# A change to a kernel

A Trainium2 kernel in raw Bass. Each change is traced through the code before it is run; then its result is given, and at the end why.

## The inputs

From the reference program:

~~~python
kernel_name = 'mk_flamingo_gated_d1_seqx_r4_f5d297'
~~~

The reference program's inputs, by name, type and shape:

~~~text
x: float32 [4, 512, 512]
ctx_512: float32 [4, 512, 128]
g_xattn: float32 [1]
g_ffn: float32 [1]
L0_xattn_W: float32 [1, 256]
L0_xattn_b: float32 [1]
L0_ffn_w1: float32 [1408, 512]
L0_ffn_w2: float32 [1408, 512]
L0_ffn_w3: float32 [512, 1408]
~~~

## The kernel

This version passes the check below. Parts that the changes do not touch are left out, as marked.

~~~python
import math
from contextlib import ExitStack
import concourse.bass as bass
from concourse import mybir
ALU = mybir.AluOpType
ACT = mybir.ActivationFunctionType
F32 = mybir.dt.float32
F16 = mybir.dt.float16
AX_X = mybir.AxisListType.X
P = 128
BANK = 512
LN_EPS = 1e-5
# ... lines 13 to 17 left out
def flamingo_gated_ffn(nc, x, ctx_in, g_xattn, g_ffn, W, b, w1, w2, w3, out):
# ... lines 19 to 38 left out
    XQ = 4
    XT = 8
    GATES = 4
    HS = 4
    HQ = 3
    HT = 4
    OUTS = 3
    BY_DVE = T - 2
    HGROUPS = [(0, 2), (2, 4), (4, 6), (6, 8), (8, 10), (10, 12), (12, 14), (14, 15), (15, 16)]
    SGROUPS = [(0, 1), (1, 2), (2, 4), (4, 8), (8, 12), (12, 16)]
    SGROUP = [n for n, (lo, hi) in enumerate(SGROUPS) for _ in range(lo, hi)]
    MGROUPS = [(0, 4), (4, 8), (8, 12), (12, 16)]
    MGROUP = [n for n, (lo, hi) in enumerate(MGROUPS) for _ in range(lo, hi)]
    HGROUP = [n for n, (lo, hi) in enumerate(HGROUPS) for _ in range(lo, hi)]
    AFFINE_ACT = [3, 4, 6]
    AFFINE_DVE = [7]
    W3_FACTOR = 1.0 / QMAX * HUGE
    PIECES = [[(0, 3), (3, 6), (6, 9), (9, 11)], [(0, 3), (3, 6), (6, 9), (9, 11)],
              [(0, 1), (1, 2), (2, 3), (3, 4)]]
    ABS_ACT = [[(0, 0, 3), (1, 5, 6), (2, 6, 8), (3, 10, 11)], [(1, 3, 6), (2, 6, 9), (3, 9, 11)], [(0, 0, 1), (1, 1, 2), (3, 3, 4)]]
    ABS_DVE = [[(1, 3, 5), (2, 8, 9), (3, 9, 10)], [(0, 0, 3)], [(2, 2, 3)]]
    NABS = 8
    GROUPS = [(j, min(j + 2, KH)) for j in range(0, KH, 2)]
    NG = len(GROUPS)
# ... lines 63 to 73 stand in the diff
    HALF = D // 2
    OUT_DVE = [[], [0, 5]]
    OUT_ACT = [[], [1, 2, 3, 4]]
    def affines(units, n):
        return len([i for i in range(n) if UNIT[i] in units])
    def count(lists, w, last):
        return sum(len(lists[i]) for i in range(w)) + len([g for g in lists[w] if g <= last])
    es = ExitStack()
    with es:
        def sb(name, shape, dt=F32):
            return es.enter_context(nc.sbuf_tensor(name, shape, dt))
        def sem(name):
            return es.enter_context(nc.semaphore(name))
        ident16 = sb("ident16", [P, P], F16)
        ident32 = sb("ident32", [P, P])
        ones = sb("ones", [P, P])
        minus_half = sb("minus_half", [P, 4])
        spread = sb("spread", [P, 5])
        g_cols = spread[:, 0:2]
        w_cols = spread[:, 3:5]
        b_quarter = sb("b_quarter", [P, 1])
        t_cols = sb("t_cols", [P, 2])
        t03 = sb("t03", [P, 1])
        t03_neg = sb("t03_neg", [P, 1])
# ... lines 98 to 120 left out
        w1q = w3q[:, :, :].rearrange("p r h -> p (r h)")[:, 0:(KH - RAW) * D].rearrange("p (t d) -> p t d", d=D)
# ... lines 122 to 162 left out
        ps = es.enter_context(nc.psum_tensor("ps", [P, 8 * BANK], F32))
# ... lines 164 to 207 left out
        w_q_pool = sem("w_q_pool")
# ... lines 209 to 211 left out
        rows_ps = sem("rows_ps")
        rows_act = sem("rows_act")
        rows_dve = sem("rows_dve")
# ... lines 215 to 266 left out
        def _(sp):
            def load_x(i):
                sp.dma_start(c_all[:, i, 0:D], x_t[i]).then_inc(x_in[i], 16)
# ... lines 270 to 272 left out
            def load_ctx(n):
                if n == B - 1:
                    sp.wait_ge(w_q_pool, count(CONV_POOL, 2, 0))
                sp.dma_start(ctx_sb[n], ctx_t[n]).then_inc(ctx_ld[n], 16)
# ... lines 277 to 282 left out
            def turn_w3(r):
                sp.wait_ge(w3_clip, r + 1)
                sp.dma_start_transpose(w3T[:, r, :, :], w3q[:, r, :]).then_inc(w3_in[r], 16)
            def turn_x(i):
                sp.wait_ge(xq_done, i + 1)
                if i >= XT:
                    sp.wait_ge(up_ps, i - XT + 1)
                sp.dma_start_transpose(xqT[:, i % XT, :, :], xq[:, i % XQ, :]).then_inc(xT_in[i % XQ], 16)
            def turn_h(t):
# ... lines 292 to 302 left out
            def store(t):
                sp.wait_ge(out_done[t % OUTS], t // OUTS + 1)
                sp.dma_start(out_t[t], out_ring[:, t % OUTS, :]).then_inc(out_st[t % OUTS], 16)
# ... lines 306 to 310 left out
            load_ctx(0)
            load_x(0)
            load_w(0, 0)
            load_w(0, 1)
            load_w(0, 2)
            load_w(0, 3)
            load_x(1)
            load_ctx(1)
            load_w(1, 0)
            load_w(1, 1)
            load_w(1, 2)
            load_w(1, 3)
            load_x(2)
            load_x(3)
            load_w(2, 0)
            load_w(2, 1)
            load_w(2, 2)
            load_w(2, 3)
            load_x(4)
            load_x(5)
            load_w_wide()
            load_ctx(2)
            load_x(6)
            load_x(7)
# ... lines 335 to 389 stand in the diff
            turn_h(15)
            store(11)
            store(12)
            store(13)
            store(14)
            store_half(0)
            store_half(1)
            for s in range(OUTS):
                sp.wait_ge(out_st[s], 16 * (len(range(s, T, OUTS)) + ((T - 1) % OUTS == s)))
        @block.gpsimd
        def _(pool):
            g = nc.gpsimd
            chain = [0]
            def link(ins):
                chain[0] += 1
                ins.then_inc(smalls_p, 1)
                pool.wait_ge(smalls_p, chain[0])
            g.memset(ones[:, :], 1.0).then_inc(consts, 1)
            link(g.memset(ident32[:, :], 0.0))
            g.affine_select(out=ident32[:, :], in_=ident32[:, :], compare_op=ALU.not_equal, fill=1.0,
                            base=0, pattern=[[-1, P]], channel_multiplier=1).then_inc(consts, 1)
            link(g.memset(ident16[:, :], 0.0))
            g.affine_select(out=ident16[:, :], in_=ident16[:, :], compare_op=ALU.not_equal, fill=1.0,
                            base=0, pattern=[[-1, P]], channel_multiplier=1).then_inc(consts, 1)
# ... lines 414 to 416 left out
            def hidden_floors():
                pool.wait_ge(wT_ps, NG)
                g.memset(hid[:, :, H:H + 1], H_FLOOR)
                g.memset(hid[:, :, H + 1:H + 2], H_EPS).then_inc(floors, 1)
# ... lines 421 to 430 left out
            def mean_x(n):
                lo, hi = MGROUPS[n]
                c = slice(lo, hi)
                pool.wait_ge(stats1, hi)
                pool.wait_ge(th_negs, n + 1)
                g.tensor_tensor(x1_mean[:, c], ln1[:, c, 0], th_neg[:, c], ALU.subtract).then_inc(x_means, 1)
            def affine_x(i):
                pool.wait_ge(icepts, UNIT[i] + 1)
                g.tensor_scalar(c_all[:, i, 0:D], c_all[:, i, 0:D], slope[:, i:i + 1], icept[:, i:i + 1], ALU.mult,
                                ALU.add).then_inc(affine_pool, 1)
            def step_x(u):
                lo, hi = UNITS[u]
                c = slice(lo, hi)
                pool.wait_ge(x_sq_done, hi)
                pool.wait_ge(x_topped, u + 1)
                link(g.tensor_tensor(rnorm[:, c], x1_sq[:, c], minus_half[:, 0:hi - lo], ALU.pow))
                g.tensor_tensor(x_step[:, 0, c], x_top[:, c], rnorm[:, c], ALU.mult).then_inc(x_stepped, 1)
            def dequant_gate(u):
                lo, hi = UNITS[u]
                pool.wait_ge(w_factored, 1)
                pool.wait_ge(x_stepped, u + 1)
                g.tensor_scalar(deq[:, 0, lo:hi], x_step[:, 0, lo:hi], w_deq[:, 0, :], None, ALU.mult).then_inc(dequants, 1)
            def dequant_up(u):
                lo, hi = UNITS[u]
                pool.wait_ge(w_factored, 2)
                pool.wait_ge(x_stepped, u + 1)
                g.tensor_scalar(deq[:, 1, lo:hi], x_step[:, 0, lo:hi], w_deq[:, 1, :], None,
                                ALU.mult).then_inc(dequant_up_0, 1)
            def dequant_x(u):
                lo, hi = UNITS[u]
                pool.wait_ge(w_factored, 2)
                pool.wait_ge(x_stepped, u + 1)
                g.tensor_tensor(deq[:, :, lo:hi], x_step[:, :, lo:hi].broadcast_to([P, 2, hi - lo]),
                                w_deq[:, :, :].broadcast_to([P, 2, hi - lo]), ALU.mult).then_inc(dequants, 1)
            def quant_x(i):
# ... lines 466 to 472 left out
            def add_mean(i):
                pool.wait_ge(xq_done, i + 1)
                pool.wait_ge(x_sq_done, i + 1)
                pool.wait_ge(x_topped, UNIT[i] + 1)
                pool.wait_ge(x_means, MGROUP[i] + 1)
                g.tensor_scalar(c_all[:, i, 0:D], c_all[:, i, 0:D], x1_mean[:, i:i + 1], 1.0, ALU.add,
                                ALU.mult).then_inc(x1_done, 1)
            def conv_rows(u):
                lo, hi = ROWS[u]
                pool.wait_ge(w_scaled, 1)
                g.tensor_scalar(w1q[:, lo - RAW:hi - RAW, :], raw[0][:, lo:hi, :], w_scale[:, 0:1], 1.0, ALU.mult,
                                ALU.mult).then_inc(w1_q, 1)
            def conv_w(w, n):
# ... lines 486 to 493 left out
            def ctx_product(n):
# ... lines 495 to 500 left out
                g.tensor_tensor(ctx_w[:, :, :, :], ctx_sb[n].rearrange("p (u t) d -> p u t d", u=1).broadcast_to([P, 2, TB, DC]),
                                w_wide[:, :, :].rearrange("p u (t d) -> p u t d", t=1).broadcast_to([P, 2, TB, DC]),
                                ALU.mult).then_inc(ctx_times_w, 1)
            def quant_h(t):
                pool.wait_ge(h_scaled, t + 1)
                if t == 0:
                    pool.wait_ge(ct_ps, PRODUCTS)
                if t >= HQ:
                    pool.wait_ge(hT_in[t % HQ], 16 * (t // HQ))
                g.tensor_scalar(hq[:, t % HQ, :], hid[:, t % HS, 0:H], h_scale[:, t:t + 1], QMAX * TINY, ALU.mult,
                                ALU.mult).then_inc(hq_done, 1)
            def dequant_h(n):
                lo, hi = HGROUPS[n]
                c = slice(lo, hi)
                pool.wait_ge(h_sq_done, hi)
                pool.wait_ge(h_topped, hi)
                if n == 0:
                    pool.wait_ge(w_factored, 3)
                link(g.tensor_tensor(h_r[:, c], h_sq[:, c], minus_half[:, 0:hi - lo], ALU.pow))
                link(g.tensor_tensor(h_step[:, c], h_top[:, c], h_r[:, c], ALU.mult))
                g.tensor_scalar(h_deq[:, c], h_step[:, c], w3_deq[:, 0:1], None, ALU.mult).then_inc(h_deq_done, 1)
            def add_x(t):
                pool.wait_ge(y_out, t + 1)
                o = out_ring[:, t % OUTS, :]
# ... lines 525 to 628 stand in the diff
            def sum_w(w, k):
                piece, lo, hi = ABS_ACT[w][k]
                n = sum(len(a) for a in ABS_ACT[:w]) + k
                if n >= 2:
                    act.wait_ge(w_abs_act, n - 1)
                act.wait_ge(w_in[w][piece], 16)
                v = raw[w][:, lo:hi, :]
                j = junk[:, n % 2, 0:(hi - lo) * v.shape[2]].rearrange("p (t d) -> p t d", t=hi - lo)
                s.activation(j, v, ACT.Abs, accum_out=w_abs[:, w, k:k + 1]).then_inc(w_abs_act, 1)
            def evac_w(w, n):
                act.wait_ge(wT_ps, n + 1)
                dst, src = transposed_w(w, n)
                s.activation(dst, src, ACT.Sign).then_inc(wT_act, 1)
            def evac_rows(t):
                act.wait_ge(w_scaled, 1)
                act.wait_ge(rows_ps, t + 1)
                s.activation(w1T[:, :, t * P:(t + 1) * P], ps_rows[t % 6].rearrange("p (k c) -> p k c", k=KD), ACT.Copy,
                             scale=w_scale[:, 0:1]).then_inc(rows_act, 1)
            def conv_w(w, n):
                act.wait_ge(w_scaled, w + 1)
                lo, hi = GROUPS[n]
                s.activation(w2q[:, lo:hi, :], raw[w][:, lo:hi, :], ACT.Copy, scale=w_scale[:, w:w + 1]).then_inc(w_q_act, 1)
            def store_sj(n):
                act.wait_ge(scores_sb, n + 1)
                act.dma_start(sj_rows[n].rearrange("(p t) -> p t", p=P),
                              s_half[:, n, 1, :]).then_inc(sj_stored[n - PRODUCTS], 16)
            def ctx_out(n):
                act.wait_ge(ct_ps, n + 1)
                s.activation(ctxT[:, n % OUTS, :], ps_y[1], ACT.Copy).then_inc(ct_sb[n], 1)
            def th_neg_x(n):
                lo, hi = MGROUPS[n]
                if n == 0:
                    act.wait_ge(t_ready, 1)
                act.wait_ge(tanh_done, hi)
                s.activation(th_neg[:, lo:hi], th_sum[:, lo:hi], ACT.Identity, bias=t03_all[:, 0:1],
                             scale=t03_neg[:, 0:1]).then_inc(th_negs, 1)
            def affine_x(i):
                act.wait_ge(slopes, SGROUP[i] + 1)
                act.wait_ge(icepts, UNIT[i] + 1)
                s.activation(c_all[:, i, 0:D], c_all[:, i, 0:D], ACT.Identity, bias=icept[:, i:i + 1],
                             scale=slope[:, i:i + 1]).then_inc(affine_act, 1)
# ... lines 670 to 673 left out
            def score(i):
# ... lines 675 to 690 left out
            def square_x(i):
# ... lines 692 to 698 left out
            def evac_x(i):
                act.wait_ge(xT_ps, i + 1)
                s.activation(xqT[:, i % XT, :, :], ps_x16[:, 0:D].rearrange("p (k c) -> p k c", k=KD),
                             ACT.Copy).then_inc(xT_sb, 1)
            def silu(t):
                act.wait_ge(dequants, UNIT[t] + 1)
                if t >= GATES:
                    act.wait_ge(h_done, t - GATES + 1)
                act.wait_ge(gate_ps, t + 1)
                s.activation(gate[:, t % GATES, :], ps_gate[:, 0:H], ACT.Silu,
                             scale=deq[:, 0, t:t + 1]).then_inc(silu_done, 1)
            def square_h(t):
# ... lines 711 to 716 left out
                    act.wait_ge(floors, 1)
                s.activation(junk[:, t % 2, 0:H + 2], hid[:, t % HS, 0:H + 2], ACT.Square, scale=H_SQUARE,
                             accum_out=h_sq[:, t:t + 1]).then_inc(h_sq_done, 1)
            def finish(t):
                act.wait_ge(h_deq_done, HGROUP[t] + 1)
                act.wait_ge(x_means, MGROUP[t] + 1)
                if t >= OUTS:
                    act.wait_ge(out_st[t % OUTS], 16 * (t // OUTS))
                elif t == 2:
                    act.wait_ge(s_summed, 1)
                act.wait_ge(y_ps, t + 1)
                s.activation(out_ring[:, t % OUTS, :], ps_y[t % 2], ACT.Identity, bias=x1_mean[:, t:t + 1],
                             scale=h_deq[:, t:t + 1]).then_inc(y_out, 1)
            for lo, src in [(0, W), (2 * DC, g_xattn.rearrange("(o a) -> o a", o=1)),
                            (2 * DC + 1, g_ffn.rearrange("(o a) -> o a", o=1)),
                            (2 * DC + 2, b.rearrange("(o a) -> o a", o=1))]:
                act.dma_start(row[0:1, lo:lo + src.shape[1]], src).then_inc(row_in, 16)
            act.wait_ge(consts, 1)
            s.activation(junk_x[:, 1, 0:1], ones[:, 0:1], ACT.Silu).then_inc(gates_th, 1)
            def gates():
                act.wait_ge(spread_sb, 1)
                act.wait_ge(gates_th, 1)
                s.activation(t_cols[:, :], g_cols, ACT.Tanh).then_inc(gates_th, 1)
            ctx_out(0)
# ... lines 741 to 855 stand in the diff
            v = nc.vector
            chain = [0]
            def link(ins):
                chain[0] += 1
                ins.then_inc(smalls_v, 1)
                dve.wait_ge(smalls_v, chain[0])
            def spread_out():
                dve.wait_ge(spread_ps, 1)
                v.tensor_scalar(b_quarter[:, :], ps_y[0][:, 2:3], 0.25, None, ALU.mult)
                v.tensor_copy(spread[:, :], ps_y[0][:, 0:5]).then_inc(spread_sb, 1)
            def gate_factors():
                dve.wait_ge(gates_th, 2)
                v.tensor_scalar(t03[:, :], t_cols[:, 0:1], 0.3, None, ALU.mult)
                v.tensor_scalar(t03_neg[:, :], t_cols[:, 0:1], -0.3 / N, None, ALU.mult)
                v.tensor_scalar(t03_all[:, :], t_cols[:, 0:1], -0.3, None, ALU.mult)
                v.tensor_scalar(t04[:, :], t_cols[:, 0:1], 0.4, None, ALU.mult).then_inc(t_ready, 1)
            def ctx_out(n):
                dve.wait_ge(ct_ps, n + 1)
                v.tensor_copy(ctxT[:, n % OUTS, :], ps_y[1]).then_inc(ct_sb[n], 1)
            def half_scores(n):
                dve.wait_ge(spread_sb, 1)
                dve.wait_ge(scores_ps, n + 1)
                at = SCORES + 2 * TB * n
                v.tensor_scalar(s_half[:, n, :, :],
                                ps_y[0][:, at:at + 2 * TB].rearrange("p (t u) -> p u t", u=2), 0.5, b_quarter[:, 0:1],
                                ALU.mult, ALU.add).then_inc(scores_sb, 1)
            def sum_scores(n):
                dve.wait_ge(ctx_times_w, n - PRODUCTS + 1)
                v.tensor_reduce(out=s_sums[:, n, :, :], in_=ctx_w[:, :, :, :], axis=AX_X, op=ALU.add).then_inc(s_summed, 1)
                dve.wait_ge(s_summed, n - PRODUCTS + 1)
                v.tensor_scalar(s_half[:, n, :, :], s_sums[:, n, :, :], 0.5, b_quarter[:, 0:1], ALU.mult, ALU.add).then_inc(scores_sb, 1)
            def stats_x(u):
# ... lines 888 to 894 left out
            def intercept(u):
# ... lines 896 to 904 left out
            def affine_x(i):
                dve.wait_ge(slopes, SGROUP[i] + 1)
                dve.wait_ge(icepts, UNIT[i] + 1)
                v.tensor_scalar(c_all[:, i, 0:D], c_all[:, i, 0:D], slope[:, i:i + 1], icept[:, i:i + 1], ALU.mult,
                                ALU.add).then_inc(affine_dve, 1)
            def make_x(u):
# ... lines 911 to 920 left out
            def max_x(u):
# ... lines 922 to 929 left out
            def sum_w(w, k):
                piece, lo, hi = ABS_DVE[w][k]
                dve.wait_ge(w_in[w][piece], 16)
                rows = raw[w][:, lo:hi, :].rearrange("p t d -> p (t d)")
                at = len(ABS_ACT[w]) + k
                v.tensor_reduce(out=w_abs[:, w, at:at + 1], in_=rows, axis=AX_X, op=ALU.add,
                                apply_absolute_value=True).then_inc(w_abs_dve, 1)
            def scale_w(w):
# ... lines 938 to 944 left out
            def weight_factor(w):
                dve.wait_ge(w_scaled, w + 1)
                if w == 2:
                    v.tensor_scalar(w3_deq[:, 0:1], w_step[:, 2:3], t_cols[:, 1:2], W3_FACTOR, ALU.mult,
                                    ALU.mult).then_inc(w_factored, 1)
                else:
                    v.tensor_scalar(w_deq[:, w, :], w_step[:, w:w + 1], (HUGE if w == 0 else 1.0) / QMAX, None, ALU.mult).then_inc(w_factored, 1)
            def conv_w(w, n):
# ... lines 953 to 959 left out
            def evac_w(w, n):
                dve.wait_ge(wT_ps, n + 1)
                dst, src = transposed_w(w, n)
                v.tensor_scalar(dst, src, -TINY, HUGE, ALU.max, ALU.mult).then_inc(wT_dve, 1)
            def evac_rows(u):
                lo, hi = ROWS[u]
                dve.wait_ge(w_scaled, 1)
                dve.wait_ge(rows_ps, u + 1)
                if u < RAW:
# ... lines 969 to 973 left out
            def clip_w1(c):
                lo, hi = CLIPS[c]
                if rows_by(ROWS_ACT, hi):
                    dve.wait_ge(rows_act, rows_by(ROWS_ACT, hi))
                if rows_by(ROWS_DVE, hi):
                    dve.wait_ge(rows_dve, rows_by(ROWS_DVE, hi))
                v.tensor_scalar(w1T[:, :, lo * P:hi * P], w1T[:, :, lo * P:hi * P], TINY, -TINY, ALU.min,
                                ALU.max).then_inc(w1_clip, 1)
            def clip_w3(r):
                if r in CONV_DVE[2]:
                    dve.wait_ge(w_q_dve, count(CONV_DVE, 2, r))
                else:
                    dve.wait_ge(w_q_pool, count(CONV_POOL, 2, r))
                v.tensor_scalar(w3q[:, r, :], w3q[:, r, :], TINY, -TINY, ALU.min, ALU.max).then_inc(w3_clip, 1)
            def hidden(t):
# ... lines 989 to 999 left out
            def max_h(t):
# ... lines 1001 to 1006 left out
                v.reciprocal(h_scale[:, t:t + 1], h_top[:, t:t + 1]).then_inc(h_scaled, 1)
            def add_x(t):
                dve.wait_ge(y_out, t + 1)
                o = out_ring[:, t % OUTS, :]
                v.tensor_tensor(o, o, c_all[:, t, 0:D], ALU.add).then_inc(out_done[t % OUTS], 1)
            def quant_last():
                t = T - 1
                dve.wait_ge(h_scaled, t + 1)
                dve.wait_ge(hT_in[t % HQ], 16 * (t // HQ))
                v.tensor_scalar(hq[:, t % HQ, :], hid[:, t % HS, 0:H], h_scale[:, t:t + 1], QMAX * TINY, ALU.mult,
                                ALU.mult).then_inc(hq_last, 1)
            def finish(t):
                dve.wait_ge(out_st[t % OUTS], 16 * (t // OUTS))
                dve.wait_ge(h_deq_done, HGROUP[t] + 1)
                dve.wait_ge(x1_done, t - BY_DVE + 1)
                dve.wait_ge(y_ps, t + 1)
                v.scalar_tensor_tensor(out=out_ring[:, t % OUTS, :], in0=ps_y[t % 2], scalar=h_deq[:, t:t + 1],
                                       in1=c_all[:, t, 0:D], op0=ALU.mult, op1=ALU.add).then_inc(out_done[t % OUTS], 1)
            def finish_half(n):
                t = T - 1
                c = slice(n * HALF, (n + 1) * HALF)
                dve.wait_ge(out_st[t % OUTS], 16 * (t // OUTS))
                dve.wait_ge(h_deq_done, HGROUP[t] + 1)
                dve.wait_ge(x1_done, t - BY_DVE + 1)
                dve.wait_ge(y_ps, t + 1 + n)
# ... lines 1032 to 1070 stand in the diff
            stats_x(4)
# ... lines 1072 to 1136 stand in the diff
            hidden(15)
            max_h(15)
            add_x(11)
            quant_last()
            add_x(12)
            add_x(13)
            finish(14)
            finish_half(0)
            finish_half(1)
        @block.tensor
        def _(pe):
            m = nc.tensor
            def spread_row():
                pe.wait_ge(row_in, 64)
                m.matmul(ps_y[0][:, 0:3], ones[0:1, :], row[0:1, 2 * DC:2 * DC + 3], start=True, stop=True)
                m.matmul(ps_y[0][:, 3:4], row[0:1, 0:DC], ones[0:1, 0:1], start=True, stop=True)
                m.matmul(ps_y[0][:, 4:5], row[0:1, DC:2 * DC], ones[0:1, 0:1], start=True, stop=True).then_inc(spread_ps, 1)
            def spare_left(by, n):
                pe.wait_ge({"spread": spread_sb, "scores": scores_sb, "sums": w_summed, "x": xT_sb}[by], n)
            def turn_ctx(n):
                pe.wait_ge(ctx_ld[n], 16)
                if n == 1:
                    pe.wait_ge(tanh_done, TB)
                for k in range(TB):
                    last = m.transpose(ps_y[1][:, k * P:(k + 1) * P], ctx_sb[n][:, k, :], ident32[:, :])
                last.then_inc(ct_ps, 1)
            def scores(n, by, last_n):
# ... lines 1164 to 1176 left out
            def turn_x(i, by, last_n):
                pe.wait_ge(xq_done, i + 1)
                spare_left(by, last_n)
                for k in range(KD):
                    last = m.transpose(ps_x16[:, k * P:(k + 1) * P], xq[:, i % XQ, k * P:(k + 1) * P], ident16[:, :])
                last.then_inc(xT_ps, 1)
            def sum_w(w, by, last_n):
                spare_left(by, last_n)
                pe.wait_ge(w_abs_act, sum(len(a) for a in ABS_ACT[:w + 1]))
                pe.wait_ge(w_abs_dve, sum(len(a) for a in ABS_DVE[:w + 1]))
                n = len(ABS_ACT[w]) + len(ABS_DVE[w])
                m.matmul(ps_y[0][:, SUMS + w * NABS:SUMS + w * NABS + n], ones[:, :], w_abs[:, w, 0:n], start=True,
                         stop=True).then_inc(w_sum_ps, 1)
# ... lines 1190 to 1194 left out
            def rows_left(t):
                if rows_by(ROWS_ACT, t + 1):
                    pe.wait_ge(rows_act, rows_by(ROWS_ACT, t + 1))
                if rows_by(ROWS_DVE, t + 1):
                    pe.wait_ge(rows_dve, rows_by(ROWS_DVE, t + 1))
            def turn_rows(u):
                lo, hi = ROWS[u]
                if u < RAW:
# ... lines 1203 to 1205 left out
                else:
                    pe.wait_ge(w1_q, u - RAW + 1)
                if u >= 6:
                    rows_left(u - 6)
                for k in range(KD):
                    for t in range(lo, hi):
                        if u < RAW:
                            last = m.transpose(ps_rows[u % 6][:, k * P:(k + 1) * P], raw[0][:, t, k * P:(k + 1) * P],
                                               ident32[:, :])
                        else:
                            at = (2 * k + t - lo) * P
                            last = m.transpose(ps_rows[u % 6].bitcast(F16)[:, at:at + P],
                                               w1q[:, t - RAW, k * P:(k + 1) * P], ident16[:, :])
                last.then_inc(rows_ps, 1)
            def turn_w(w, n):
                lo, hi = GROUPS[n]
                k = w * NG + n
                if n < 3:
                    rows_left([3, 4, 5][n])
                else:
                    w_left(w, n - 3)
                if n in CONV_DVE[w]:
                    pe.wait_ge(w_q_dve, count(CONV_DVE, w, n))
                elif n in CONV_ACT[w]:
                    pe.wait_ge(w_q_act, count(CONV_ACT, w, n))
                else:
                    pe.wait_ge(w_q_pool, count(CONV_POOL, w, n))
                at = 0
                for d in range(KD):
                    for t in range(lo, hi):
                        last = m.transpose(ps_w16[k % 3][:, at:at + P], w2q[:, t, d * P:(d + 1) * P], ident16[:, :])
                        at += P
                last.then_inc(wT_ps, 1)
            def product(i, w, bank, done):
                if i >= BY_PE:
                    pe.wait_ge(xT_in[i % XQ], 16 * ((i - BY_PE) // XQ + 1))
                else:
                    pe.wait_ge(xT_sb, i + 1)
# ... lines 1244 to 1250 stand in the diff
                    for k in range(KD):
                        last = m.matmul(bank[:, lo:hi], xqT[:, i % XT, k, :], wT[w][:, k, lo:hi], start=(k == 0),
                                        stop=(k == KD - 1))
                last.then_inc(done, 1)
            def gate_product(t):
                if t >= 1:
                    pe.wait_ge(silu_done, t)
                product(t, 0, ps_gate, gate_ps)
            def up_product(t):
                if t == 0:
                    w_left(1, NG - 1)
                else:
                    pe.wait_ge(h_done, t)
                product(t, 1, ps_up, up_ps)
            def last_product(t):
                if t == 0:
                    pe.wait_ge(w_scaled, 3)
                    for r in range(KD):
                        pe.wait_ge(w3_in[r], 16)
                    pe.wait_ge(scores_sb, PRODUCTS)
                    pe.wait_ge(xT_sb, BY_PE)
                elif t == 1:
                    pe.wait_ge(sj_sb, PRODUCTS - len(DIRECT))
                else:
                    pe.wait_ge(y_out, t - 1)
                pe.wait_ge(hT_in[t % HQ], 16 * (t // HQ + 1))
                if t == T - 1:
                    pe.wait_ge(silu_done, T)
                    for n in range(2):
                        for k in range(KH):
                            last = m.matmul(ps_last[n], hqT[:, t % HT, k, :],
                                            w3T[:, n * KD // 2:(n + 1) * KD // 2, k, :], start=(k == 0), stop=(k == KH - 1))
                        last.then_inc(y_ps, 1)
                    return
                for k in range(KH):
                    last = m.matmul(ps_y[t % 2], hqT[:, t % HT, k, :], w3T[:, :, k, :], start=(k == 0), stop=(k == KH - 1))
                last.then_inc(y_ps, 1)
            pe.wait_ge(consts, 3)
            turn_ctx(0)
            spread_row()
            scores(0, "spread", 1)
            spread_scores(0)
# ... lines 1293 to 1310 stand in the diff
            turn_w(1, 3)
# ... lines 1312 to 1318 stand in the diff
            up_product(1)
            gate_product(2)
            up_product(2)
            gate_product(3)
            up_product(3)
            gate_product(4)
            up_product(4)
            gate_product(5)
            up_product(5)
# ... lines 1328 to 1361 stand in the diff
            last_product(14)
            last_product(15)
_INS = ['x', 'ctx_512', 'g_xattn', 'g_ffn', 'L0_xattn_W', 'L0_xattn_b', 'L0_ffn_w1', 'L0_ffn_w2', 'L0_ffn_w3']
_OUTS = [((4, 512, 512), 'float32')]
def kernel(**inputs):
    import numpy as _np
    import concourse.bacc as _bacc
    from concourse import mybir as _mybir
    from concourse.bass_utils import run_bass_kernel_spmd as _run
    nc = _bacc.Bacc("TRN2", target_bir_lowering=False, num_devices=1)
    arrays, args = {}, []
    for name in _INS:
        a = _np.ascontiguousarray(inputs[name])
        arrays[f"in_{name}_dram"] = a
        args.append(nc.dram_tensor(f"in_{name}_dram", a.shape, _mybir.dt.from_np(a.dtype), kind="ExternalInput").ap())
    for i, (shape, dtype) in enumerate(_OUTS):
        dt = _mybir.dt.from_np(_np.dtype(dtype))
        args.append(nc.dram_tensor(f"out_{i}_dram", shape, dt, kind="ExternalOutput").ap())
    flamingo_gated_ffn(nc, *args)
    r = _run(nc, [arrays], core_ids=[0])
    return r.results[0]["out_0_dram"]
~~~

## The check

Each version is built for the chip and then run in the instruction-level simulator with its race detector on. The run must end, and the outputs must be finite and agree with the reference within bounds. A version can fail by a data race, a semaphore race, a deadlock, NaN or inf, wrong values, a read of memory that it has not written, or a refusal by the build. The simulator fills memory that was never written with NaN and refuses most reads of bytes that still belong to an earlier tile.

## Change 1, to the kernel above

~~~diff
--- before.py
+++ after.py
@@ -63,11 +63,11 @@
     CONV_DVE = [[], [0, 5], []]
     CONV_ACT = [[], [1], []]
     CONV_POOL = [[], [2, 3, 4], [0, 1, 2, 3]]
-    ROWS = [(t, t + 1) for t in range(7)] + [(7, 9), (9, 11)]
-    RAW = 7
+    ROWS = [(t, t + 1) for t in range(5)] + [(5, 7), (7, 9), (9, 11)]
+    RAW = 5
     CLIPS = [(0, 4), (4, RAW)]
-    ROWS_ACT = [0, 4, 5]
-    ROWS_DVE = [1, 2, 3, 6, 7, 8]
+    ROWS_ACT = [0, 4]
+    ROWS_DVE = [1, 2, 3, 5, 6, 7]
     DIRECT = [0]
     PRODUCTS = 2
     LATE = [n for n in range(B) if n >= PRODUCTS]
@@ -335,55 +335,55 @@
             load_x(8)
             load_x(9)
             load_x(10)
-            load_x(11)
             turn_x(2)
             turn_x(3)
+            load_x(11)
+            load_x(12)
+            turn_h(0)
             turn_x(4)
-            turn_w3(0)
-            load_x(12)
             load_x(13)
             turn_x(5)
             load_x(14)
             load_x(15)
             spread_sj(2)
-            turn_h(0)
+            load_ctx(3)
+            turn_w3(0)
             turn_x(6)
             turn_w3(1)
-            load_ctx(3)
             turn_w3(2)
             turn_w3(3)
             turn_h(1)
             turn_x(7)
             turn_h(2)
+            turn_h(3)
+            turn_x(8)
             spread_sj(3)
-            turn_x(8)
-            turn_h(3)
             turn_h(4)
+            store(0)
             turn_h(5)
             turn_x(9)
-            store(0)
+            store(1)
             turn_x(10)
+            turn_h(6)
             turn_x(11)
-            turn_h(6)
-            store(1)
             store(2)
             turn_x(12)
             turn_h(7)
             store(3)
+            turn_x(13)
             turn_h(8)
+            turn_x(14)
             turn_h(9)
             store(4)
+            turn_x(15)
             store(5)
-            turn_x(13)
-            turn_x(14)
-            turn_x(15)
             store(6)
             turn_h(10)
+            turn_h(11)
             store(7)
-            turn_h(11)
+            store(8)
             turn_h(12)
             turn_h(13)
-            store(8)
             store(9)
             turn_h(14)
             store(10)
@@ -525,104 +525,105 @@
                 g.tensor_tensor(o, o, c_all[:, t, 0:D], ALU.add).then_inc(out_done[t % OUTS], 1)
             slopes_x(0)
             affine_x(0)
+            conv_rows(5)
+            conv_rows(6)
+            conv_rows(7)
             slopes_x(1)
+            step_x(0)
+            affine_x(1)
             quant_x(0)
-            affine_x(1)
-            conv_rows(7)
-            step_x(0)
-            conv_rows(8)
+            dequant_gate(0)
+            quant_x(1)
             slopes_x(2)
             conv_w(1, 2)
             conv_w(1, 3)
             conv_w(1, 4)
             affine_x(2)
             affine_x(3)
-            quant_x(1)
-            dequant_gate(0)
+            dequant_up(0)
             step_x(1)
-            dequant_up(0)
+            hidden_floors()
             dequant_x(1)
             ctx_product(2)
-            hidden_floors()
             quant_x(2)
             slopes_x(3)
             step_x(2)
             quant_x(3)
+            dequant_x(2)
             conv_w(2, 0)
+            quant_h(0)
             conv_w(2, 1)
-            dequant_x(2)
             quant_x(4)
             quant_x(5)
+            mean_x(0)
+            conv_w(2, 2)
             step_x(3)
-            quant_h(0)
             dequant_x(3)
-            conv_w(2, 2)
-            quant_h(1)
-            quant_x(6)
-            quant_x(7)
             conv_w(2, 3)
             dequant_h(0)
+            quant_x(6)
+            quant_h(1)
+            ctx_product(3)
+            quant_x(7)
             step_x(4)
             slopes_x(4)
-            ctx_product(3)
-            mean_x(0)
             affine_x(8)
             dequant_x(4)
-            mean_x(1)
             quant_h(2)
             affine_x(9)
+            quant_h(3)
+            mean_x(1)
+            quant_x(8)
+            quant_x(9)
             dequant_h(1)
-            quant_x(8)
-            quant_h(3)
+            quant_h(4)
+            step_x(5)
             add_x(0)
-            quant_h(4)
+            dequant_x(5)
             quant_h(5)
-            quant_x(9)
-            step_x(5)
-            dequant_x(5)
+            add_x(1)
             dequant_h(2)
-            add_x(1)
+            quant_x(10)
+            quant_h(6)
             slopes_x(5)
-            quant_x(10)
+            quant_x(11)
             add_x(2)
-            quant_x(11)
             step_x(6)
+            dequant_h(3)
+            quant_h(7)
             dequant_x(6)
-            quant_h(6)
-            dequant_h(3)
+            quant_x(12)
+            affine_x(14)
+            affine_x(15)
+            quant_x(13)
+            dequant_h(4)
             add_x(4)
-            quant_h(7)
-            quant_x(12)
-            add_x(5)
-            affine_x(14)
+            quant_x(14)
+            mean_x(2)
+            step_x(7)
+            mean_x(3)
+            dequant_x(7)
             quant_h(8)
             quant_h(9)
-            dequant_h(4)
-            affine_x(15)
+            add_x(5)
+            quant_h(10)
+            step_x(8)
             add_x(6)
-            step_x(7)
-            quant_x(13)
-            quant_x(14)
-            mean_x(2)
+            dequant_x(8)
+            quant_h(11)
             quant_x(15)
             add_x(8)
-            dequant_x(7)
-            quant_h(10)
-            mean_x(3)
+            quant_h(12)
+            quant_h(13)
+            add_mean(14)
+            quant_h(14)
             add_x(9)
-            step_x(8)
             dequant_h(5)
-            dequant_x(8)
-            quant_h(11)
             dequant_h(6)
-            quant_h(12)
-            add_mean(14)
-            quant_h(13)
+            add_x(10)
             dequant_h(7)
-            quant_h(14)
-            add_x(10)
+            add_mean(15)
             dequant_h(8)
-            add_mean(15)
         @block.scalar
         def _(act):
             s = nc.scalar
@@ -741,115 +742,114 @@
             gates()
             sum_w(0, 0)
             score(0)
+            score(1)
             sum_w(0, 1)
-            score(1)
+            score(2)
             sum_w(0, 2)
             sum_w(0, 3)
-            score(2)
-            square_x(0)
             score(3)
             evac_rows(0)
+            square_x(0)
+            ctx_out(1)
             evac_rows(4)
-            ctx_out(1)
-            evac_rows(5)
             sum_w(1, 0)
+            sum_w(1, 1)
             evac_x(0)
-            sum_w(1, 1)
             sum_w(1, 2)
             scores_out(1)
+            sum_w(2, 0)
             conv_w(1, 1)
-            sum_w(2, 0)
             sum_w(2, 1)
             evac_w(1, 1)
             evac_w(1, 2)
+            th_neg_x(0)
             evac_w(1, 3)
             evac_w(1, 4)
+            evac_x(1)
             square_x(1)
             score(4)
             silu(0)
-            evac_x(1)
+            score(5)
             sum_w(2, 2)
+            score(6)
             square_x(2)
             square_x(3)
-            score(5)
             silu(1)
-            score(6)
+            score(7)
             affine_x(4)
-            score(7)
             affine_x(5)
-            store_sj(2)
+            square_h(0)
             silu(2)
             affine_x(6)
-            th_neg_x(0)
             square_x(4)
+            th_neg_x(1)
+            affine_x(7)
             square_x(5)
-            affine_x(7)
             silu(3)
-            square_h(0)
+            store_sj(2)
+            square_h(1)
+            square_x(6)
             silu(4)
-            square_x(6)
-            square_h(1)
             score(8)
+            silu(5)
             square_x(7)
-            silu(5)
+            score(9)
+            store_sj(3)
+            score(10)
+            score(11)
             square_h(2)
-            th_neg_x(1)
-            score(9)
+            silu(6)
+            affine_x(10)
+            finish(0)
+            affine_x(11)
             square_h(3)
-            silu(6)
-            finish(0)
-            store_sj(3)
             square_x(8)
             square_h(4)
-            score(10)
-            score(11)
             silu(7)
-            affine_x(10)
-            affine_x(11)
+            square_x(9)
+            score(12)
+            finish(1)
+            finish(2)
+            score(13)
             square_h(5)
-            square_x(9)
+            score(14)
+            silu(8)
             square_x(10)
-            finish(1)
+            finish(3)
             th_neg_x(2)
+            square_h(6)
             square_x(11)
-            score(12)
-            score(13)
-            square_h(6)
-            finish(2)
-            silu(8)
-            score(14)
+            silu(9)
             square_h(7)
-            silu(9)
+            score(15)
+            square_x(12)
+            finish(4)
+            silu(10)
+            th_neg_x(3)
+            finish(5)
             square_h(8)
-            finish(3)
-            silu(10)
-            finish(4)
-            square_x(12)
-            score(15)
             square_x(13)
-            finish(5)
+            silu(11)
             square_h(9)
-            silu(11)
+            square_x(14)
             square_h(10)
             finish(6)
+            square_h(11)
+            silu(12)
+            silu(13)
+            square_x(15)
+            square_h(12)
             finish(7)
+            silu(14)
             finish(8)
-            silu(12)
-            square_x(14)
-            square_x(15)
-            square_h(11)
-            silu(13)
+            square_h(13)
+            silu(15)
             finish(9)
-            th_neg_x(3)
-            square_h(12)
-            square_h(13)
-            silu(14)
             finish(10)
-            silu(15)
+            finish(11)
             square_h(14)
+            finish(12)
             square_h(15)
-            finish(11)
-            finish(12)
             finish(13)
         @block.vector
         def _(dve):
@@ -1032,39 +1032,39 @@
                 v.scalar_tensor_tensor(out=out_ring[:, t % OUTS, c], in0=ps_last[n], scalar=h_deq[:, t:t + 1],
                                        in1=c_all[:, t, c], op0=ALU.mult, op1=ALU.add).then_inc(out_done[t % OUTS], 1)
             spread_out()
+            stats_x(0)
             gate_factors()
-            stats_x(0)
             half_scores(0)
+            intercept(0)
             sum_w(0, 0)
-            intercept(0)
             sum_w(0, 1)
             make_x(0)
             sum_w(0, 2)
             stats_x(1)
             scale_w(0)
+            max_x(0)
             evac_rows(1)
-            max_x(0)
+            evac_rows(2)
+            evac_rows(3)
             intercept(1)
-            evac_rows(2)
             sum_w(1, 0)
             half_scores(1)
-            evac_rows(3)
+            make_x(1)
+            clip_w1(0)
+            max_x(1)
+            weight_factor(0)
+            stats_x(2)
             evac_rows(6)
-            clip_w1(0)
-            clip_w1(1)
-            make_x(1)
-            stats_x(2)
             scale_w(1)
-            weight_factor(0)
             evac_rows(7)
             conv_w(1, 0)
             intercept(2)
-            evac_rows(8)
+            weight_factor(1)
+            evac_w(1, 0)
+            sum_w(2, 0)
             conv_w(1, 5)
-            evac_w(1, 0)
-            max_x(1)
-            weight_factor(1)
-            sum_w(2, 0)
+            evac_rows(5)
+            clip_w1(1)
             stats_x(3)
             evac_w(1, 5)
             make_x(2)
@@ -1072,65 +1072,65 @@
             max_x(2)
             hidden(0)
             sum_scores(2)
+            scale_w(2)
             intercept(3)
-            scale_w(2)
             max_h(0)
             hidden(1)
+            intercept(4)
             make_x(3)
-            intercept(4)
             max_x(3)
             hidden(2)
-            clip_w3(0)
             make_x(4)
+            weight_factor(2)
             max_h(1)
             hidden(3)
             max_x(4)
-            clip_w3(1)
+            clip_w3(0)
             stats_x(5)
             hidden(4)
+            clip_w3(1)
             clip_w3(2)
+            clip_w3(3)
             stats_x(6)
-            weight_factor(2)
-            clip_w3(3)
             hidden(5)
+            sum_scores(3)
+            max_h(2)
             intercept(5)
-            max_h(2)
-            sum_scores(3)
             max_h(3)
+            intercept(6)
+            stats_x(7)
+            hidden(6)
             make_x(5)
             max_x(5)
-            stats_x(7)
-            hidden(6)
-            intercept(6)
             max_h(4)
+            hidden(7)
+            max_h(5)
             make_x(6)
-            max_h(5)
+            stats_x(8)
+            max_h(6)
             max_x(6)
-            hidden(7)
-            max_h(6)
-            stats_x(8)
+            max_h(7)
             hidden(8)
+            max_h(8)
             intercept(7)
             affine_x(12)
-            max_h(7)
-            max_h(8)
             hidden(9)
             affine_x(13)
             make_x(7)
+            max_x(7)
+            intercept(8)
+            max_h(9)
             hidden(10)
-            max_x(7)
-            max_h(9)
-            intercept(8)
+            make_x(8)
             max_h(10)
+            max_x(8)
             add_x(3)
-            make_x(8)
-            max_x(8)
             hidden(11)
             hidden(12)
             max_h(11)
-            add_x(7)
             hidden(13)
             max_h(12)
+            add_x(7)
             max_h(13)
             hidden(14)
             max_h(14)
@@ -1244,7 +1244,7 @@
                 for c, (lo, hi) in enumerate(CHUNKS):
                     if i == 0:
                         if w == 0:
-                            rows_left([6, 7, 8][c])
+                            rows_left([6, 7, 7][c])
                             pe.wait_ge(w1_clip, min(c + 1, len(CLIPS)))
                         else:
                             w_left(w, NG - 1)
@@ -1293,18 +1293,18 @@
             turn_rows(0)
             turn_rows(1)
             turn_rows(2)
-            sum_w(0, "scores", 1)
             turn_rows(3)
             turn_rows(4)
-            turn_rows(5)
+            sum_w(0, "scores", 1)
             turn_ctx(1)
             scores(1, "sums", 1)
+            turn_x(0, "scores", 2)
+            turn_rows(5)
             turn_rows(6)
-            turn_x(0, "scores", 2)
             turn_rows(7)
-            turn_rows(8)
             spread_scores(1)
             sum_w(1, "x", 1)
+            turn_x(1, "sums", 2)
             turn_w(1, 0)
             turn_w(1, 1)
             turn_w(1, 2)
@@ -1312,7 +1312,6 @@
             turn_w(1, 4)
             turn_w(1, 5)
             gate_product(0)
-            turn_x(1, "sums", 2)
             up_product(0)
             gate_product(1)
             sum_w(2, "x", 2)
@@ -1328,34 +1327,34 @@
             gate_product(6)
             up_product(6)
             last_product(0)
+            last_product(1)
             gate_product(7)
-            last_product(1)
+            up_product(7)
             last_product(2)
             gate_product(8)
-            up_product(7)
+            up_product(8)
             last_product(3)
-            up_product(8)
             last_product(4)
             gate_product(9)
             up_product(9)
+            last_product(5)
             gate_product(10)
             up_product(10)
-            last_product(5)
+            last_product(6)
             gate_product(11)
-            last_product(6)
             up_product(11)
             gate_product(12)
+            up_product(12)
             last_product(7)
-            last_product(8)
-            up_product(12)
-            last_product(9)
             gate_product(13)
             up_product(13)
-            last_product(10)
             gate_product(14)
+            last_product(8)
             up_product(14)
+            last_product(9)
             gate_product(15)
             up_product(15)
+            last_product(10)
             last_product(11)
             last_product(12)
             last_product(13)
~~~

### Trace

1. The diff, in order.
- Constants: `ROWS` goes from nine units to eight, `RAW` 7 to 5, `CLIPS` to (0,4),(4,5), `ROWS_ACT` to [0,4], `ROWS_DVE` to [1,2,3,5,6,7].
- Through `RAW`, `w1q` (a view of `w3q`) grows from 4 to 6 row tiles.
- SP: loads, turns and stores move.
- Pool: `conv_rows(5..7)` replaces 7 and 8; quant, dequant, add calls move.
- ACT: `evac_rows(5)` goes; square, silu, finish calls move.
- DVE: `evac_rows(8)` goes; calls for 5, 6, 7 stand, with `clip_w1` moved.
- `product`: `rows_left([6, 7, 7][c])`.
- PE: `turn_rows(8)` goes; turns, sums and products move.

2. Unit table. Units 0 to 4 are single raw tiles; 5=(5,7), 6=(7,9), 7=(9,11). Tiles 0..10 are each covered once. `conv_rows(u)` writes `w1q[:, lo-RAW:hi-RAW]`: [0:2], [2:4], [4:6]. The view holds 6*512 = 3072 elements. `w3T[:, r, :, :]` takes `w3q[:, r, :]` of H = 11*128 = 1408 columns, KD = 4 rows, so 5632 elements are present. It fits.

3. Does the longer `w1q`, which now reaches into row 2 of `w3q`, meet `conv_w(2, 2)` before PE has read it? The body of Pool's `conv_w` is left out. `hidden_floors()` precedes `conv_w(2, 0)` on Pool and holds `pool.wait_ge(wT_ps, NG)`. The sixth `turn_w` follows every `turn_rows` on PE, and the Trainium skill states that MATMULs complete in program order. All reads of `w1q` are over by then, so rows 0 to 2 are safe.

4. `w1_q` counts: Pool calls units 5, 6, 7 in that order, so values 1, 2, 3 match `pe.wait_ge(w1_q, u - RAW + 1)`. `conv_rows` waits `w_scaled` 1, which `scale_w(0)` raises. Before it on DVE stand `make_x(0)` and `stats_x(1)`; Pool has already issued `affine_x(0)`. No cycle shows there.

5. Reuse of `ps_rows[u % 6]`. `turn_rows(6)` takes slot 0 after `rows_left(0)`, and `turn_rows(7)` slot 1 after `rows_left(1)`. `rows_left(0)` needs `rows_act` 1; `rows_left(1)` also needs `rows_dve` 1. DVE's first row evacuation is unit 1. Both close.

6. The ACT count: calls `evac_rows(0)`, `evac_rows(4)`, in list order. `clip_w1(1)` covers tile 4 and waits `rows_act` 2 and `rows_dve` 3. DVE evacuates 1, 2, 3 first, so that holds.

7. The DVE count: is the call order the order of `ROWS_DVE`? After the change DVE runs `evac_rows(1)`, `(2)`, `(3)`, then `evac_rows(6)`, `scale_w(1)`, `evac_rows(7)`, `conv_w(1, 0)`, `intercept(2)`, `weight_factor(1)`, `evac_w(1, 0)`, `sum_w(2, 0)`, `conv_w(1, 5)`, and only then `evac_rows(5)`. The list says 5, 6, 7. So `rows_dve` is 4 after unit 6, 5 after unit 7, 6 after unit 5. The definition of `rows_by` is left out; its use (`rows_by(ROWS_DVE, t + 1)`) makes it the number of listed units below its second argument. The old order 1,2,3,6,7,8 agreed with the old list.

8. Who relies on unit 5? `turn_w` holds `rows_left([3, 4, 5][n])` for n < 3. For n=2, `rows_left(5)` waits `rows_act` 2 and `rows_dve` for units below 6: 1, 2, 3, 5, which is 4. `evac_rows(6)` makes it 4. The wait therefore passes with unit 5 still unread.

9. Does the write meet that slot? `turn_w(1, 2)` has k = NG + 2 = 8 and writes `ps_w16[8 % 3]`, slot 2. The declaration of `ps_w16` is left out, but the mapping n=0,1,2 to row slots 3,4,5 shows which slots it reuses: slot 2 lies on `ps_rows[5]`. The eight banks fit this: six for rows and two for `ps_y`.

10. Could another wait order PE behind `evac_rows(5)`? Before `turn_w(1, 2)` PE has `turn_x(1, "sums", 2)`, released by `scale_w(1)` and `xq_done`; `turn_w(1, 0)`, released by `conv_w(1, 0)`; `turn_w(1, 1)`, released by ACT's `conv_w(1, 1)`. Then `turn_w(1, 2)` waits `w_q_pool` for Pool's `conv_w(1, 2)`. All DVE calls named stand before `evac_rows(5)`. Pool's stretch up to `conv_w(1, 2)` shows no printed wait on `rows_dve`. Moreover `evac_w(1, 0)` waits `wT_ps` 1, so `evac_rows(5)` always starts after `turn_w(1, 0)` has finished, with `sum_w(2, 0)` and `conv_w(1, 5)` still between. PE is then free to transpose into the bank that DVE has yet to read. The Trainium skill says that engines run independently and that PE and DVE in one bank and quadrant at once collide.

11. Gate products. Chunk 0 waits `rows_left(6)`, `rows_dve` 5; chunks 1 and 2 wait 6, which is all. PE also passes `turn_w(1, 5)`, which waits `conv_w(1, 5)` on DVE. Tiles 5 and 6 would belong to the later chunks and are covered by the full count.

12. Deadlock over the moved calls. `turn_h(0)` stands before `turn_x(4)` on SP; Pool's `quant_h(0)` stands before `quant_x(4)`, and it needs `max_h(0)`, which needs early products. `spread_sj(2)` depends on ACT's `store_sj(2)`, after `silu(3)`; that needs x tiles up to 3, turned earlier. `load_ctx(3)` waits on `conv_w(2, 0)`, which precedes `quant_h(0)`. None of these closes a cycle.

13. Is step 7 a semaphore race? All `rows_dve` increments come from DVE in one order, so the value identifies the same increments each run. What is unordered is the PSUM access: PE's transposes of `turn_w(1, 2)` against DVE's read in `evac_rows(5)`. Wrong w1 columns for tiles 5 and 6 could follow, but the detector meets the unordered pair first. Forecast: a data race on the bank of `ps_rows[5]`.

Verdict before the run: it fails with a data race (chance of passing: 4 in 100).

### Result

The version failed with a data race.

~~~text
PsumBankConflict: PSUM bank conflict (core 0): PE WRITE(ps) and the earlier DVE READ(ps) both use PSUM bank 5, partitions 0-31, and nothing orders them: the earlier instruction is DVE instruction #49 and engine PE is only synchronized with DVE instructions through #42.
Prior Instruction I-1083 : DVE TensorScalarPtr wait:S[rows_ps]>=6 out=[dt.float16@w1T_set+640:[[5632, 128], [1408, 4], [1, 256]]] in=[dt.float16@ps_set+5120:[[8192, 128], [1, 1024]], 0.00000005960464477539063, -0.00000005960464477539063] op0=AluOpType.min reverse0=False op1=AluOpType.max reverse1=False apply_transpose=False is_tensor_scalar_addr=False is_scalar_tensor_tensor=False is_tensor_tensor_scan=False negate_second_output=False  update:S[rows_dve]++1
Current Instruction I-1556 :  PE Matmult wait:S[w_q_pool]>=1 out=[dt.float16@ps_set+5120:[[8192, 128], [1, 128]]] in=[dt.float16@ident16_set:[[128, 128], [1, 128]], dt.float16@hqT_set+2048:[[5632, 128], [1, 128]]] start_tensor_calc=True stop_tensor_calc=True is_transpose=True tile_size=(128, 128) tile_position=(0, 0) 
~~~

## Trying a fix

Step 7, with steps 8 to 10, found this fault. DVE #49 is `evac_rows(5)` (`rows_ps`>=6, elements from 5120, bank 5). The PE write is in `turn_w(1, 2)`; PE is ordered behind DVE only through #42. The order of `ROWS_DVE` must be restored.

~~~diff
--- before.py
+++ after.py
@@ -1055,4 +1055,5 @@
             weight_factor(0)
             stats_x(2)
+            evac_rows(5)
             evac_rows(6)
             scale_w(1)
@@ -1064,5 +1065,4 @@
             sum_w(2, 0)
             conv_w(1, 5)
-            evac_rows(5)
             clip_w1(1)
             stats_x(3)
~~~

The DVE calls again follow `ROWS_DVE`, so a `rows_dve` count of 4 includes unit 5 and `rows_left(5)` protects its bank. No new wait cycle arises: `evac_rows(6)` already needs `rows_ps` 7, which PE reaches after unit 5. Totals stay 6, and `clip_w1(1)` keeps its place. The remaining risk is a second race or deadlock among the many moved calls whose bodies are left out. Chance of passing: 84 in 100.

The patched version passed the check.

The pass confirms the order cure: unit 5 is read before `rows_dve` reaches 4; it says nothing of a chip, on which the patched version was not run. Only the late place of `evac_rows(5)` is given up. The cause's "must be restored" is too strong: by the printed waits, `rows_left(7)` in `turn_w(1, 2)` would also order PE behind the read, though no run tested it. The patch leans on `rows_by`, which is left out.

## Why change 1 failed

The deciding rule, that a count which each unit's call raises on one engine covers a unit only where that unit's call is among the calls that the count includes, comes from the code.

In the passing kernel unit 5 belonged to ACT. `ROWS_ACT` was [0, 4, 5], called in that order, so `rows_act` 3 meant that unit 5 had been read.

The Trainium skill's PSUM page says that a PE write and a VectorE read of one bank and quadrant at once collide, with mostly wrong data read. An early transpose would also overwrite the unread values. By that page a run on a chip in which the two met would end with the collision error; none was made.

The trace in hindsight. The forecast was right, for the right cause. Steps 7 and 8 decided it: the call order was set against `ROWS_DVE`, and the count was followed into `rows_left(5)`.

Step 9 inferred from the wait mapping that slot 2 of `ps_w16` lies on the bank of `ps_rows[5]`, and step 7 inferred `rows_by` from its use. The message confirms the shared bank and the unit. Step 10's other releases rested partly on left-out bodies; the message settles that none of them ordered PE behind the read. The patched version keeps the moves that step 12 weighed and passes, which settles the deadlock doubt in the simulator.

To carry over. When a change reassigns or reorders units that an engine counts with a semaphore, compare the actual call order on each engine with the list that turns a unit into a count, then follow each consumer's count to the unit that really supplies it.
